# A change to a kernel

A Trainium2 kernel in raw Bass. Each change is traced through the code before it is run; then its result is given, and at the end why.

## The inputs

From the reference program:

~~~python
kernel_name = 'mk_vit_tower_d1_tok_img768_r4_f95233'
~~~

The reference program's inputs, by name, type and shape:

~~~text
x: float32 [64, 3, 96, 96]
L0_tok_proj_w: float32 [192, 768]
L0_tok_proj_b: float32 [192]
L0_tok_cls_token: float32 [1, 1, 192]
L0_tok_pos_embedding: float32 [1, 37, 192]
L0_attn_W_lin: float32 [576, 192]
L0_attn_b_lin: float32 [576]
L0_attn_conv_w: float32 [576, 1, 3]
L0_attn_conv_b: float32 [576]
L0_attn_W_out: float32 [192, 192]
L0_attn_b_out: float32 [192]
L0_attn_h_param: float32 [2, 192, 512]
L0_attn_win_b: float32 [1, 192, 1]
L0_attn_alphas: float32 [1, 192, 1]
L0_attn_Bmat: float32 [2, 1, 192, 1]
L0_ffn_weights_in: float32 [21, 192]
L0_ffn_weights_out: float32 [21, 192]
~~~

## The kernel

This version passes the check below.

~~~python
from contextlib import ExitStack
import numpy as np
import concourse.bass as bass
from concourse import mybir
F32 = mybir.dt.float32
ALU = mybir.AluOpType
ACT = mybir.ActivationFunctionType
AX_X = mybir.AxisListType.X
IMAGES = 64
CHANNELS_IN, SIDE, PATCH = 3, 96, 16
PATCHES = (SIDE // PATCH) ** 2
SEQ = PATCHES + 1
POS = 40
TILE_IMAGES = 3
ROWS = TILE_IMAGES * POS
TILES = -(-IMAGES // TILE_IMAGES)
SLOTS = TILES * TILE_IMAGES
D = 192
KDIM = CHANNELS_IN * PATCH * PATCH
KCH = KDIM // 128
GROUPS = 3
DG = D // GROUPS
ORDERS = 2
ZC = (ORDERS + 1) * D
ZCH = [(c, min(128, ZC - c)) for c in range(0, ZC, 128)]
EPS = 1e-5
MAXLEN = 512
NODES = 21
TREE = 31
BATCH = 4
STEPS = [list(range(t, min(t + BATCH, TILES))) for t in range(0, TILES, BATCH)]
COPIES = 10
BLK = 8
NBLK = DG // BLK
LATE = 4
HALVES = [sum(STEPS[:LATE], []), sum(STEPS[LATE:], [])]
def build(nc, xT, wproj, posb, wlinA, wlinB, convw, woutA, woutB, filt, fpar, lags, ident, wffi, wffo, out):
    ctx = ExitStack()
    with ctx:
        def sb(name, shape):
            return ctx.enter_context(nc.sbuf_tensor(name, shape, F32))
        def sem(name):
            return ctx.enter_context(nc.semaphore(name))
        bank = [ctx.enter_context(nc.psum_tensor(f"bank{i}", [128, 512], F32)) for i in range(8)]
        ident_sb = sb("ident_sb", [128, 128])
        wproj_sb = sb("wproj_sb", [128, KCH, D])
        posb_sb = sb("posb_sb", [ROWS, 2, D])
        pos_sb = sb("pos_sb", [ROWS, D])
        wlinA_sb = sb("wlinA_sb", [128, ZC])
        wlinB_sb = sb("wlinB_sb", [128, ZC])
        convw_sb = sb("convw_sb", [128, len(ZCH), 4])
        woutA_sb = sb("woutA_sb", [128, D])
        woutB_sb = sb("woutB_sb", [128, D])
        wffi_sb = sb("wffi_sb", [128, 2, NODES])
        wffo_sb = sb("wffo_sb", [128, D])
        neghalf = sb("neghalf", [ROWS, BATCH])
        xbuf = sb("xbuf", [128, BATCH, KCH * ROWS])
        h = sb("h", [ROWS, TILES, D])
        u = sb("u", [ROWS, 2 * BATCH, D])
        stats = sb("stats", [ROWS, 2, 6])
        mv = sb("mv", [ROWS, TILES, 2])
        vareps = sb("vareps", [ROWS, BATCH])
        rstd = sb("rstd", [ROWS, TILES])
        uTA = sb("uTA", [128, BATCH * ROWS])
        uTB = sb("uTB", [128, BATCH * ROWS])
        zc = sb("zc", [128, 2, len(ZCH), BATCH * ROWS])
        nmax = sb("nmax", [ROWS, TILES, ORDERS])
        esum = sb("esum", [ROWS, TILES, ORDERS])
        rsum = sb("rsum", [ROWS, TILES, ORDERS])
        stage = sb("stage", [ROWS, BATCH, GROUPS, ORDERS + 1, DG])
        X3 = sb("X3", [ROWS, SLOTS, ORDERS + 1, DG])
        filt_sb = sb("filt_sb", [128, 2, ORDERS, 2 * POS])
        fpar_sb = sb("fpar_sb", [128, 2, 4])
        lags_sb = sb("lags_sb", [128, POS])
        env = sb("env", [128, 2, POS])
        fabs = sb("fabs", [128, 2, ORDERS, POS])
        rnorm = sb("rnorm", [128, ORDERS, POS])
        ones_sb = sb("ones_sb", [128, 128])
        scratch = nc.dram_tensor("filter_rows", [2 * 128, ORDERS, COPIES * 2 * POS], F32, kind="Internal").ap()
        toep = [sb(f"toep{i}", [ROWS, DG, ROWS]) for i in range(ORDERS)]
        xflat = xbuf[:, :, :].rearrange("p a b -> p (a b)")
        zflat = zc[:, 0].rearrange("p a b -> p (a b)")
        ytmp = [zflat[0:ROWS, k * 512:(k + 1) * 512].rearrange("p (a b) -> p a b", a=BLK) for k in range(2)]
        vTA = [xflat[:, k * ROWS:(k + 1) * ROWS] for k in range(2)]
        vTB = [xflat[:, (2 + k) * ROWS:(3 + k) * ROWS] for k in range(2)]
        n2TA, n2TB = uTA, uTB
        tflat = toep[0][:, :, :].rearrange("p a b -> p (a b)")
        used = [0]
        def part(n):
            used[0] += n
            return tflat[:, used[0] - n:used[0]]
        act_ = [part(len(ts) * NODES).rearrange("p (t n) -> p t n", n=NODES) for ts in HALVES]
        sgn = [part(len(ts) * 15).rearrange("p (t n) -> p t n", n=15) for ts in HALVES]
        reach = [part(len(ts) * (TREE + 1)).rearrange("p (t n) -> p t n", n=TREE + 1) for ts in HALVES]
        coef = [part(len(ts) * (TREE + 1)).rearrange("p (t n) -> p t n", n=TREE + 1) for ts in HALVES]
        q = [part(len(ts) * 8).rearrange("p (t n) -> p t n", n=8) for ts in HALVES]
        last = [part(len(ts) * 6).rearrange("p (t n) -> p t n", n=6) for ts in HALVES]
        sums = [part(len(ts) * 2).rearrange("p (t n) -> p t n", n=2) for ts in HALVES]
        coefT = sb("coefT", [128, 2, BATCH * ROWS])
        w_first = sem("w_first")
        w_rest = sem("w_rest")
        w_late = sem("w_late")
        w_filt = sem("w_filt")
        x_in = [sem(f"x_in{k}") for k in range(BATCH)]
        const_ready = sem("const_ready")
        ones_ready = sem("ones_ready")
        pos_ready = sem("pos_ready")
        tok_ready = sem("tok_ready")
        h_ready = sem("h_ready")
        st_ready = sem("st_ready")
        mv_ready = sem("mv_ready")
        ve_ready = sem("ve_ready")
        rstd_ready = sem("rstd_ready")
        u_ready = sem("u_ready")
        uT_ready = sem("uT_ready")
        uT_copied = sem("uT_copied")
        z_ready = sem("z_ready")
        tap2_ready = sem("tap2_ready")
        tap1_ready = sem("tap1_ready")
        zc_ready = sem("zc_ready")
        xs_ready = sem("xs_ready")
        v_ready = sem("v_ready")
        max_ready = sem("max_ready")
        exp_ready = sem("exp_ready")
        rsum_ready = sem("rsum_ready")
        gate_ready = sem("gate_ready")
        vtok_ready = sem("vtok_ready")
        moved = [sem(f"moved{k}") for k in range(2)]
        env_exp = sem("env_exp")
        filt_step = sem("filt_step")
        norm_all = sem("norm_all")
        filt_saved = sem("filt_saved")
        toep_zero = sem("toep_zero")
        toep_in = [sem(f"toep_in{i}") for i in range(ORDERS)]
        y_ready = sem("y_ready")
        gated = sem("gated")
        v_added = sem("v_added")
        wout_ready = sem("wout_ready")
        vT_ready = sem("vT_ready")
        vT_copied = sem("vT_copied")
        o_ready = sem("o_ready")
        h2_ready = sem("h2_ready")
        st2_ready = sem("st2_ready")
        mv2_ready = sem("mv2_ready")
        ve2_ready = sem("ve2_ready")
        rstd2_ready = sem("rstd2_ready")
        n2_ready = sem("n2_ready")
        n2T_ready = sem("n2T_ready")
        n2T_copied = sem("n2T_copied")
        logit_ready = sem("logit_ready")
        gelu_ready = sem("gelu_ready")
        tree = sem("tree")
        coef_ready = sem("coef_ready")
        cT_ready = sem("cT_ready")
        cT_copied = sem("cT_copied")
        ffn_ready = sem("ffn_ready")
        out_ready = sem("out_ready")
        stored = sem("stored")
        BACK = {1: [0], 2: [1], 3: [2, 3]}
        def back(g, c):
            return [STEPS[g][k] for k in BACK.get(c, []) if 0 <= g and k < len(STEPS[g])]
        def at(g, k):
            return STEPS[g][k:k + 1] if 0 <= g < len(STEPS) and k >= 0 else []
        PAIRS = [[ts[k], ts[k + 1]] for ts in STEPS for k in range(0, len(ts), 2)]
        MOVES = GROUPS * TILE_IMAGES
        def f_bank(p):
            return bank[(3, 0, 1, 4)[p % 4]]
        def v_bank(t):
            return bank[1 if t % 2 else 7]
        def xs_bank(t):
            return bank[3 if t % 2 else 6]
        def tok_bank(t):
            return bank[t % 2 if t < 2 * BATCH else 0]
        block = ctx.enter_context(nc.Block())
        @block.sync
        def _(sp):
            sp.dma_start(wproj_sb[:, :, :], wproj).then_inc(w_first, 16)
            def load(t):
                if t >= BATCH:
                    sp.wait_ge(tok_ready, t - BATCH + 1)
                sp.dma_start(xbuf[:, t % BATCH, :], xT[t]).then_inc(x_in[t % BATCH], 16)
            load(0)
            sp.dma_start(posb_sb[:, :, :], posb).then_inc(w_first, 16)
            for t in STEPS[0][1:]:
                load(t)
            for dst, src in ((ident_sb[:, :], ident), (wlinA_sb[:, :], wlinA), (wlinB_sb[:, :], wlinB),
                             (convw_sb[:, :, :], convw)):
                sp.dma_start(dst, src).then_inc(w_rest, 16)
            for t in STEPS[1]:
                load(t)
            for dst, src in ((woutA_sb[:, :], woutA), (woutB_sb[:, :], woutB),
                             (wffi_sb[:, :, :], wffi), (wffo_sb[:, :], wffo)):
                sp.dma_start(dst, src).then_inc(w_late, 16)
            def move(p):
                sp.wait_ge(gate_ready, 2 * p + 2)
                sp.wait_ge(vtok_ready, 2 * p + 2)
                t0, s0 = 2 * p, (2 * p) % BATCH
                for j in range(TILE_IMAGES):
                    for g in range(GROUPS):
                        sp.dma_start(
                            X3[g * POS:(g + 1) * POS, TILE_IMAGES * t0 + j:TILE_IMAGES * (t0 + 1) + j + 1:TILE_IMAGES]
                            .rearrange("p b a d -> p b (a d)"),
                            stage[j * POS:(j + 1) * POS, s0:s0 + 2, g].rearrange("p t a d -> p t (a d)"),
                        ).then_inc(moved[p % 2], 16)
            for t in STEPS[2]:
                load(t)
            for g in range(len(STEPS)):
                ahead = STEPS[g + 3] if g + 3 < len(STEPS) else []
                for t in ahead[:3]:
                    load(t)
                move(STEPS[g][0] // 2)
                for t in ahead[3:]:
                    load(t)
                if len(STEPS[g]) > 2:
                    move(STEPS[g][2] // 2)
            for p in range(len(PAIRS)):
                sp.wait_ge(out_ready, p + 1)
                sp.dma_start(out[:, 2 * p:2 * p + 2, :], h[:, 2 * p:2 * p + 2, :]).then_inc(stored, 16)
            sp.wait_ge(stored, 16 * len(PAIRS))
        @block.gpsimd
        def _(pool):
            for dst, src in ((filt_sb[:, :, :, :], filt), (fpar_sb[:, :, :], fpar), (lags_sb[:, :], lags)):
                pool.dma_start(dst, src).then_inc(w_filt, 16)
            nc.gpsimd.memset(neghalf[:, :], -0.5).then_inc(const_ready, 1)
            nc.gpsimd.memset(zc[:, :, :, :], 0.0).then_inc(const_ready, 1)
            nc.gpsimd.memset(ones_sb[:, :], 1.0).then_inc(const_ready, 1)
            nc.gpsimd.memset(coefT[:, :, :], 0.0).then_inc(const_ready, 1)
            for i in range(ORDERS):
                nc.gpsimd.memset(toep[i][:, :, :], 0.0).then_inc(toep_zero, 1)
            def rsqrt(g, var, mv_sem, ve_sem, out_sem):
                ts = STEPS[g]
                pool.wait_ge(mv_sem, ts[-1] + 1)
                nc.gpsimd.tensor_scalar(vareps[:, 0:len(ts)], mv[:, ts[0]:ts[-1] + 1, 1], EPS, None, ALU.add).then_inc(ve_sem, 1)
                pool.wait_ge(ve_sem, g + 1)
                nc.gpsimd.tensor_tensor(rstd[:, ts[0]:ts[-1] + 1], vareps[:, 0:len(ts)], neghalf[:, 0:len(ts)],
                                        ALU.pow).then_inc(out_sem, 1)
            pool.wait_ge(const_ready, 4)
            rsqrt(0, mv, mv_ready, ve_ready, rstd_ready)
            rsqrt(1, mv, mv_ready, ve_ready, rstd_ready)
            pool.wait_ge(filt_step, 9)
            for c in range(2):
                for i in range(ORDERS):
                    pool.dma_start(
                        scratch[c * 128:(c + 1) * 128, i].rearrange("p (b l) -> p b l", b=COPIES),
                        filt_sb[:, c, i].unsqueeze(1).broadcast_to([128, COPIES, 2 * POS])).then_inc(filt_saved, 16)
            pool.wait_ge(filt_saved, 16 * 2 * ORDERS)
            pool.wait_ge(toep_zero, ORDERS)
            def shifts(i):
                copy, row, channel = 2 * POS, COPIES * 2 * POS, ORDERS * COPIES * 2 * POS
                for g in range(GROUPS):
                    for m0 in range(0, POS, COPIES):
                        src = bass.AP(scratch.tensor, g * DG * channel + i * row + POS - m0,
                                      [[copy - 1, COPIES], [channel, DG], [1, POS]])
                        pool.dma_start(toep[i][g * POS + m0:g * POS + m0 + COPIES, :, g * POS:(g + 1) * POS],
                                       src).then_inc(toep_in[i], 16)
            shifts(0)
            def softmax_scale(t):
                pool.wait_ge(exp_ready, 2 * t + 2)
                pool.wait_ge(rsum_ready, t + 1)
                for i in range(ORDERS):
                    s = stage[:, t % BATCH, :, i, :]
                    ins = nc.gpsimd.tensor_scalar(s, s, rsum[:, t, i:i + 1], None, ALU.mult)
                ins.then_inc(gate_ready, 1)
            for g in range(len(STEPS)):
                if g + 2 < len(STEPS):
                    rsqrt(g + 2, mv, mv_ready, ve_ready, rstd_ready)
                for t in STEPS[g]:
                    softmax_scale(t)
                if g == 1:
                    shifts(1)
            for g in range(len(STEPS)):
                rsqrt(g, mv, mv2_ready, ve2_ready, rstd2_ready)
        @block.scalar
        def _(act):
            def evac_T(src, pair, ready, copied, dstA, dstB):
                act.wait_ge(ready, pair + 1)
                c = (2 * pair % BATCH) * ROWS
                nc.scalar.copy(dstA[:, c:c + 2 * ROWS], src[0:128, 0:2 * ROWS]).then_inc(copied, 1)
                nc.scalar.copy(dstB[0:64, c:c + 2 * ROWS], src[0:64, 2 * ROWS:4 * ROWS]).then_inc(copied, 1)
            act.wait_ge(w_filt, 16 * 3)
            for c in range(2):
                nc.scalar.activation(env[:, c], lags_sb[:, :], ACT.Exp, scale=fpar_sb[:, c, 0:1]).then_inc(env_exp, 1)
            act.wait_ge(w_rest, 16 * 4)
            act.wait_ge(const_ready, 4)
            def last_tap(g, c):
                n = len(ZCH) * g + c
                m, imgs = ZCH[c][1], len(STEPS[g]) * TILE_IMAGES
                act.wait_ge(z_ready, n + 1)
                if g >= 2 and c == 0:
                    act.wait_ge(v_ready, STEPS[g - 1][0])
                dst = zc[0:m, g % 2, c, 0:imgs * POS].rearrange("p (b l) -> p b l", l=POS)[:, :, 0:SEQ]
                src = bank[4 + n % 2][0:m, 0:imgs * SEQ].rearrange("p (b l) -> p b l", l=SEQ)
                nc.scalar.activation(dst, src, ACT.Identity, bias=convw_sb[0:m, c, 3:4],
                                     scale=convw_sb[0:m, c, 2:3]).then_inc(tap2_ready, 1)
            def exponentials(t):
                act.wait_ge(max_ready, t + 1)
                if t >= BATCH:
                    p = (t - BATCH) // 2
                    act.wait_ge(moved[p % 2], 16 * MOVES * (p // 2 + 1))
                for i in range(ORDERS):
                    nc.scalar.activation(
                        stage[:, t % BATCH, :, i, :],
                        xs_bank(t)[0:ROWS, i * D:(i + 1) * D].rearrange("p (g d) -> p g d", g=GROUPS),
                        ACT.Exp, bias=nmax[:, t, i:i + 1], accum_out=esum[:, t, i:i + 1]).then_inc(exp_ready, 1)
            def u_evac(g):
                for p in range(STEPS[g][0] // 2, STEPS[g][-1] // 2 + 1):
                    evac_T(bank[2], p, uT_ready, uT_copied, uTA, uTB)
            u_evac(0)
            for g in range(len(STEPS) + 1):
                for c in range(len(ZCH)):
                    if g < len(STEPS):
                        last_tap(g, c)
                    for t in back(g - 1, c):
                        exponentials(t)
                if g + 1 < len(STEPS):
                    u_evac(g + 1)
            def vT_evac(t):
                act.wait_ge(vT_ready, t + 1)
                if t >= 2:
                    act.wait_ge(o_ready, t - 1)
                src = bank[t % 2][0:64, 0:3 * ROWS].rearrange("p (j g l) -> p g j l", g=GROUPS, j=TILE_IMAGES)
                for g, dst in enumerate((vTA[t % 2][0:64], vTA[t % 2][64:128], vTB[t % 2][0:64])):
                    nc.scalar.copy(dst.rearrange("p (j l) -> p j l", j=TILE_IMAGES), src[:, g]).then_inc(vT_copied, 1)
            def n2_evac(g):
                for p in range(STEPS[g][0] // 2, STEPS[g][-1] // 2 + 1):
                    evac_T(bank[2], p, n2T_ready, n2T_copied, n2TA, n2TB)
            def gelu(k):
                act.wait_ge(logit_ready, k + 1)
                n = len(HALVES[k])
                nc.scalar.activation(act_[k], bank[3 if k == 0 else 6][0:ROWS, 0:n * NODES].rearrange("p (t n) -> p t n", n=NODES),
                                     ACT.Gelu).then_inc(gelu_ready, 1)
            def c_evac(g):
                act.wait_ge(cT_ready, g + 1)
                if g >= 2:
                    act.wait_ge(ffn_ready, 2 * (g - 1))
                n = len(STEPS[g]) * ROWS
                nc.scalar.copy(coefT[0:NODES, g % 2, 0:n], bank[7][0:NODES, 0:n]).then_inc(cT_copied, 1)
            for g in range(len(STEPS)):
                for t in STEPS[g]:
                    vT_evac(t)
                if g >= 1:
                    n2_evac(g - 1)
                if g == LATE:
                    gelu(0)
            n2_evac(len(STEPS) - 1)
            gelu(1)
            for g in range(len(STEPS)):
                c_evac(g)
        @block.vector
        def _(dve):
            def tt(o, a, b, op):
                return nc.vector.tensor_tensor(o, a, b, op)
            nc.vector.memset(uTB[64:128, :], 0.0).then_inc(ones_ready, 1)
            dve.wait_ge(ones_ready, 1)
            nc.vector.memset(uTB[64:65, :], 1.0).then_inc(ones_ready, 1)
            dve.wait_ge(w_first, 32)
            tt(pos_sb[:, :], posb_sb[:, 0], posb_sb[:, 1], ALU.add).then_inc(pos_ready, 1)
            dve.wait_ge(pos_ready, 1)
            def moments(t, h_sem, st_sem, mv_sem):
                dve.wait_ge(h_sem, t + 1)
                nc.vector.bn_stats(stats[:, t % 2], h[:, t]).then_inc(st_sem, 1)
                dve.wait_ge(st_sem, t + 1)
                nc.vector.bn_aggr(mv[:, t], stats[:, t % 2]).then_inc(mv_sem, 1)
            def embed(t):
                dve.wait_ge(tok_ready, t + 1)
                tt(h[:, t], tok_bank(t)[0:ROWS, 0:D], pos_sb[:, :], ALU.add).then_inc(h_ready, 1)
                moments(t, h_ready, st_ready, mv_ready)
            def normalise(ts, rstd_sem, out_sem):
                for t in ts:
                    dve.wait_ge(rstd_sem, t // BATCH + 1)
                    nc.vector.tensor_scalar(u[:, t % (2 * BATCH)], h[:, t], mv[:, t, 0:1], rstd[:, t:t + 1],
                                            ALU.subtract, ALU.mult).then_inc(out_sem, 1)
            def first_taps(g, c):
                n = len(ZCH) * g + c
                m, imgs = ZCH[c][1], len(STEPS[g]) * TILE_IMAGES
                dst = zc[0:m, g % 2, c, 0:imgs * POS].rearrange("p (b l) -> p b l", l=POS)
                src = bank[4 + n % 2][0:m, 0:imgs * SEQ].rearrange("p (b l) -> p b l", l=SEQ)
                dve.wait_ge(tap2_ready, n + 1)
                nc.vector.scalar_tensor_tensor(dst[:, :, 1:SEQ], src[:, :, 0:SEQ - 1], convw_sb[0:m, c, 1:2],
                                               dst[:, :, 1:SEQ], ALU.mult, ALU.add).then_inc(tap1_ready, 1)
                dve.wait_ge(tap1_ready, n + 1)
                nc.vector.scalar_tensor_tensor(dst[:, :, 2:SEQ], src[:, :, 0:SEQ - 2], convw_sb[0:m, c, 0:1],
                                               dst[:, :, 2:SEQ], ALU.mult, ALU.add).then_inc(zc_ready, 1)
            def maxima_and_v(t):
                dve.wait_ge(xs_ready, t + 1)
                nc.vector.tensor_reduce(nmax[:, t, :], xs_bank(t)[0:ROWS, 0:2 * D].rearrange("p (a d) -> p a d", a=2),
                                        AX_X, ALU.max, negate=True).then_inc(max_ready, 1)
                dve.wait_ge(v_ready, t + 1)
                if t >= BATCH:
                    p = (t - BATCH) // 2
                    dve.wait_ge(moved[p % 2], 16 * MOVES * (p // 2 + 1))
                tt(stage[:, t % BATCH, :, ORDERS, :], v_bank(t)[0:ROWS, 0:D].rearrange("p (g d) -> p g d", g=GROUPS),
                   u[:, t % (2 * BATCH)].rearrange("p (g d) -> p g d", g=GROUPS), ALU.add).then_inc(vtok_ready, 1)
            def inverse_sums(t):
                dve.wait_ge(exp_ready, 2 * t + 2)
                nc.vector.reciprocal(rsum[:, t, :], esum[:, t, :]).then_inc(rsum_ready, 1)
            def filters():
                done = [0]
                def step(*made):
                    for ins in made:
                        ins.then_inc(filt_step, 1)
                        done[0] += 1
                    dve.wait_ge(filt_step, done[0])
                f = filt_sb[:, :, :, POS:POS + SEQ]
                fa = fabs[:, :, :, 0:SEQ]
                dve.wait_ge(w_filt, 16 * 3)
                dve.wait_ge(env_exp, 2)
                step(*(nc.vector.scalar_tensor_tensor(
                    f[:, c], env[:, c, 0:SEQ].unsqueeze(1).broadcast_to([128, ORDERS, SEQ]), fpar_sb[:, c, 1:2],
                    f[:, c], ALU.add, ALU.mult) for c in range(2)))
                step(nc.vector.tensor_scalar(fa.rearrange("p c i l -> p (c i) l"), f.rearrange("p c i l -> p (c i) l"), -1.0, None, ALU.mult))
                step(tt(fa.rearrange("p c i l -> p (c i) l"), fa.rearrange("p c i l -> p (c i) l"),
                        f.rearrange("p c i l -> p (c i) l"), ALU.max))
                dve.wait_ge(norm_all, 1)
                sums_ = bank[3][0:128, 0:ORDERS * SEQ].rearrange("p (i l) -> p i l", i=ORDERS)
                step(nc.vector.reciprocal(rnorm[:, :, 0:SEQ], sums_))
                step(*(tt(f[:, c], f[:, c], rnorm[:, :, 0:SEQ], ALU.mult) for c in range(2)))
                step(*(tt(f[:, c, :, 0:1], f[:, c, :, 0:1], fpar_sb[:, c, 2:4].unsqueeze(2), ALU.add) for c in range(2)))
            for t in STEPS[0]:
                embed(t)
            normalise(STEPS[0], rstd_ready, u_ready)
            for t in STEPS[1]:
                embed(t)
            filters()
            for g in range(len(STEPS) + 1):
                for c in range(len(ZCH)):
                    if g < len(STEPS):
                        first_taps(g, c)
                    for t in back(g - 1, c - 1):
                        inverse_sums(t)
                    for t in back(g - 1, c):
                        maxima_and_v(t)
                    for k in BACK.get(c, []):
                        for t in at(g + 1, k):
                            if t >= 2 * BATCH:
                                dve.wait_ge(vtok_ready, t - 2 * BATCH + 1)
                            normalise([t], rstd_ready, u_ready)
                    for t in at(g + 2, c) if c < 3 else []:
                        embed(t)
                for t in at(g + 2, 3):
                    embed(t)
            dve.wait_ge(w_late, 16 * 4)
            tt(woutA_sb[:, 0:128], woutA_sb[:, 0:128], ident_sb[:, :], ALU.add).then_inc(wout_ready, 1)
            tt(woutB_sb[0:64, 128:D], woutB_sb[0:64, 128:D], ident_sb[0:64, 0:64], ALU.add).then_inc(wout_ready, 1)
            for k in range(2):
                nc.vector.memset(vTB[k][64:128, :], 0.0).then_inc(wout_ready, 1)
            dve.wait_ge(wout_ready, 4)
            for k in range(2):
                nc.vector.memset(vTB[k][64:65, :], 1.0).then_inc(wout_ready, 1)
            n = 0
            for i in range(ORDERS):
                for k in range(NBLK):
                    dve.wait_ge(y_ready, n + 1)
                    gate = X3[:, 0:IMAGES, i, k * BLK:(k + 1) * BLK].rearrange("p b d -> p d b")
                    v = X3[:, 0:IMAGES, ORDERS, k * BLK:(k + 1) * BLK].rearrange("p b d -> p d b")
                    y = bank[[0, 1, 4, 5][n % 4]][0:ROWS, :].rearrange("p (d b) -> p d b", d=BLK)
                    tt(ytmp[n % 2], y, gate, ALU.mult).then_inc(gated, 1)
                    dve.wait_ge(gated, n + 1)
                    tt(v, v, ytmp[n % 2], ALU.add).then_inc(v_added, 1)
                    n += 1
            def residual(ts):
                for t in ts:
                    dve.wait_ge(o_ready, t + 1)
                    tt(h[:, t], bank[4 + t % 2][0:ROWS, 0:D], h[:, t], ALU.add).then_inc(h2_ready, 1)
                    moments(t, h2_ready, st2_ready, mv2_ready)
            steps = [0]
            def link(ins):
                ins.then_inc(tree, 1)
                steps[0] += 1
                dve.wait_ge(tree, steps[0])
            def walk(k):
                ts = HALVES[k]
                a, s, r, c, qq = act_[k], sgn[k], reach[k], coef[k], q[k]
                dve.wait_ge(gelu_ready, k + 1)
                logits = bank[3 if k == 0 else 6][0:ROWS, 0:len(ts) * NODES].rearrange("p (t n) -> p t n", n=NODES)
                link(nc.vector.tensor_scalar(s, logits[:, :, 0:15], 0.0, None, ALU.is_gt))
                nc.vector.tensor_copy(r[:, :, 2:3], s[:, :, 0:1])
                nc.vector.tensor_scalar(r[:, :, 1:2], s[:, :, 0:1], -1.0, 1.0, ALU.mult, ALU.add)
                link(tt(c[:, :, 2:3], a[:, :, 0:1], s[:, :, 0:1], ALU.mult))
                link(tt(c[:, :, 1:2], a[:, :, 0:1], c[:, :, 2:3], ALU.subtract))
                for lo, hi in ((1, 3), (3, 7), (7, 15)):
                    w = hi - lo
                    right = slice(2 * lo + 2, 2 * hi + 1, 2)
                    left = slice(2 * lo + 1, 2 * hi, 2)
                    tt(r[:, :, right], r[:, :, lo:hi], s[:, :, lo:hi], ALU.mult)
                    link(tt(qq[:, :, 0:w], r[:, :, lo:hi], a[:, :, lo:hi], ALU.mult))
                    tt(r[:, :, left], r[:, :, lo:hi], r[:, :, right], ALU.subtract)
                    link(tt(c[:, :, right], qq[:, :, 0:w], s[:, :, lo:hi], ALU.mult))
                    link(tt(c[:, :, left], qq[:, :, 0:w], c[:, :, right], ALU.subtract))
                nl = NODES - 1
                nc.vector.tensor_reduce(sums[k][:, :, 0:1], c[:, :, nl:TREE], AX_X, ALU.add)
                link(nc.vector.tensor_reduce(sums[k][:, :, 1:2], r[:, :, nl:TREE], AX_X, ALU.add))
                link(nc.vector.tensor_copy(r[:, :, nl:nl + 1], sums[k][:, :, 1:2]))
                link(tt(last[k], r[:, :, 15:NODES], a[:, :, 15:NODES], ALU.mult))
                link(nc.vector.tensor_reduce(sums[k][:, :, 1:2], last[k], AX_X, ALU.add))
                link(tt(sums[k][:, :, 0:1], sums[k][:, :, 0:1], sums[k][:, :, 1:2], ALU.add))
                link(nc.vector.scalar_tensor_tensor(c[:, :, nl:nl + 1], a[:, :, nl:nl + 1], 5.0,
                                                    sums[k][:, :, 0:1], ALU.mult, ALU.add))
                nc.vector.memset(c[:, :, 0:1], 0.0).then_inc(coef_ready, 1)
            for g in range(len(STEPS)):
                residual(STEPS[g][:1])
                if g >= 1:
                    if g >= 3:
                        dve.wait_ge(n2T_ready, STEPS[g - 3][-1] // 2 + 1)
                    normalise(STEPS[g - 1], rstd2_ready, n2_ready)
                residual(STEPS[g][1:])
            normalise(STEPS[-1], rstd2_ready, n2_ready)
            walk(0)
            walk(1)
            for p in range(len(PAIRS)):
                dve.wait_ge(ffn_ready, p + 1)
                tt(h[:, 2 * p:2 * p + 2].rearrange("p t d -> p (t d)"), f_bank(p)[0:ROWS, 0:2 * D],
                   h[:, 2 * p:2 * p + 2].rearrange("p t d -> p (t d)"), ALU.add).then_inc(out_ready, 1)
        @block.tensor
        def _(pe):
            mm = nc.tensor.matmul
            def embed(t):
                pe.wait_ge(x_in[t % BATCH], 16 * (t // BATCH + 1))
                if t >= 2 * BATCH:
                    pe.wait_ge(h_ready, t)
                elif t >= 2:
                    pe.wait_ge(h_ready, t - 1)
                for c in range(KCH):
                    ins = mm(tok_bank(t)[0:ROWS, 0:D], xbuf[:, t % BATCH, c * ROWS:(c + 1) * ROWS],
                             wproj_sb[:, c, :], start=(c == 0), stop=(c == KCH - 1))
                ins.then_inc(tok_ready, 1)
            def turn(p, src_sem, ready, copied):
                pe.wait_ge(src_sem, 2 * p + 2)
                if p:
                    pe.wait_ge(copied, 2 * p)
                for k in range(2):
                    s = u[:, (2 * p + k) % (2 * BATCH), :]
                    nc.tensor.transpose(bank[2][0:128, k * ROWS:(k + 1) * ROWS], s[:, 0:128], ident_sb[0:ROWS, 0:ROWS])
                for k in range(2):
                    s = u[:, (2 * p + k) % (2 * BATCH), :]
                    ins = nc.tensor.transpose(bank[2][0:64, (2 + k) * ROWS:(3 + k) * ROWS], s[:, 128:D],
                                              ident_sb[0:ROWS, 0:ROWS])
                ins.then_inc(ready, 1)
            def in_project(g, c):
                n = len(ZCH) * g + c
                (c0, m), imgs = ZCH[c], len(STEPS[g]) * TILE_IMAGES
                pe.wait_ge(uT_copied, STEPS[g][-1] + 1)
                if n >= 2:
                    pe.wait_ge(zc_ready, n - 1)
                dst = bank[4 + n % 2][0:m, 0:imgs * SEQ].rearrange("p (b l) -> p b l", l=SEQ)
                for w, src, rows, a in ((wlinA_sb, uTA, 128, True), (wlinB_sb, uTB, 128, False)):
                    rhs = src[0:rows, 0:imgs * POS].rearrange("p (b l) -> p b l", l=POS)[:, :, 0:SEQ]
                    ins = mm(dst, w[0:rows, c0:c0 + m], rhs, start=a, stop=not a)
                ins.then_inc(z_ready, 1)
            def turn_back(t):
                g = t // BATCH
                pe.wait_ge(zc_ready, len(ZCH) * (g + 1))
                if t >= 2:
                    pe.wait_ge(exp_ready, 2 * (t - 1))
                    pe.wait_ge(vtok_ready, t - 1)
                cols = slice((t % BATCH) * ROWS, (t % BATCH + 1) * ROWS)
                for c in range(3):
                    ins = nc.tensor.transpose(xs_bank(t)[0:ROWS, c * 128:(c + 1) * 128], zc[:, g % 2, c, cols], ident_sb[:, :])
                ins.then_inc(xs_ready, 1)
                nc.tensor.transpose(v_bank(t)[0:ROWS, 0:128], zc[:, g % 2, 3, cols], ident_sb[:, :])
                nc.tensor.transpose(v_bank(t)[0:ROWS, 128:D], zc[0:64, g % 2, 4, cols],
                                    ident_sb[0:64, 0:64]).then_inc(v_ready, 1)
            pe.wait_ge(w_first, 32)
            for t in STEPS[0]:
                embed(t)
            for t in STEPS[1]:
                embed(t)
            pe.wait_ge(filt_step, 4)
            pe.wait_ge(const_ready, 4)
            for c in range(2):
                ins = mm(bank[3][0:128, 0:ORDERS * SEQ].rearrange("p (i l) -> p i l", i=ORDERS), ones_sb[:, :],
                         fabs[:, c, :, 0:SEQ], start=(c == 0), stop=(c == 1))
            ins.then_inc(norm_all, 1)
            pe.wait_ge(w_rest, 16 * 4)
            pe.wait_ge(const_ready, 4)
            pe.wait_ge(ones_ready, 2)
            for p in range(2):
                turn(p, u_ready, uT_ready, uT_copied)
            for g in range(len(STEPS) + 1):
                for c in range(len(ZCH)):
                    if g < len(STEPS):
                        in_project(g, c)
                    for t in back(g - 1, c):
                        turn_back(t)
                    for t in at(g + 2, c) if c < 3 else []:
                        embed(t)
                for t in at(g + 1, 0):
                    turn(t // 2, u_ready, uT_ready, uT_copied)
                for t in at(g + 2, 3):
                    embed(t)
                for t in at(g + 1, 2):
                    turn(t // 2, u_ready, uT_ready, uT_copied)
            for k in range(2):
                n_pairs = len([p for p in range(len(PAIRS)) if p % 2 == k])
                pe.wait_ge(moved[k], 16 * MOVES * n_pairs)
            n = 0
            for i in range(ORDERS):
                pe.wait_ge(toep_in[i], 16 * GROUPS * POS // COPIES)
                for k in range(NBLK):
                    if n >= 4:
                        pe.wait_ge(gated, n - 3)
                    if i:
                        pe.wait_ge(v_added, k + 1)
                    for j in range(BLK):
                        d = k * BLK + j
                        ins = mm(bank[[0, 1, 4, 5][n % 4]][0:ROWS, j * IMAGES:(j + 1) * IMAGES], toep[i][:, d, :],
                                 X3[:, 0:IMAGES, ORDERS, d], start=True, stop=True)
                    ins.then_inc(y_ready, 1)
                    n += 1
            pe.wait_ge(v_added, n)
            pe.wait_ge(wout_ready, 6)
            def v_turn(t):
                if t >= 2:
                    pe.wait_ge(vT_copied, 3 * (t - 1))
                for j in range(TILE_IMAGES):
                    ins = nc.tensor.transpose(bank[t % 2][0:64, j * ROWS:(j + 1) * ROWS],
                                              X3[:, TILE_IMAGES * t + j, ORDERS, :], ident_sb[0:ROWS, 0:ROWS])
                ins.then_inc(vT_ready, 1)
            def project(t):
                pe.wait_ge(vT_copied, 3 * (t + 1))
                if t >= 2:
                    pe.wait_ge(h2_ready, t - 1)
                mm(bank[4 + t % 2][0:ROWS, 0:D], vTA[t % 2], woutA_sb[:, :], start=True, stop=False)
                mm(bank[4 + t % 2][0:ROWS, 0:D], vTB[t % 2], woutB_sb[:, :], start=False, stop=True).then_inc(o_ready, 1)
            def logits(g):
                for p in range(STEPS[g][0] // 2, STEPS[g][-1] // 2 + 1):
                    turn(p, n2_ready, n2T_ready, n2T_copied)
                pe.wait_ge(n2T_copied, STEPS[g][-1] + 1)
                half = 0 if g < LATE else 1
                for t in STEPS[g]:
                    o = (t - HALVES[half][0]) * NODES
                    dst = bank[3 if half == 0 else 6][0:ROWS, o:o + NODES]
                    c = (t % BATCH) * ROWS
                    mm(dst, n2TA[:, c:c + ROWS], wffi_sb[:, 0, :], start=True, stop=False)
                    ins = mm(dst, n2TB[:, c:c + ROWS], wffi_sb[:, 1, :], start=False, stop=True)
                if g in (LATE - 1, len(STEPS) - 1):
                    ins.then_inc(logit_ready, 1)
            def tree_out(g):
                ts = STEPS[g]
                half = 0 if g < LATE else 1
                pe.wait_ge(coef_ready, half + 1)
                if g:
                    pe.wait_ge(cT_copied, g)
                for n_, t in enumerate(ts):
                    ins = nc.tensor.transpose(bank[7][0:NODES, n_ * ROWS:(n_ + 1) * ROWS],
                                              coef[half][:, t - HALVES[half][0], 0:NODES], ident_sb[0:ROWS, 0:ROWS])
                ins.then_inc(cT_ready, 1)
                pe.wait_ge(cT_copied, g + 1)
                for k in range(0, len(ts), 2):
                    p = ts[k] // 2
                    if p >= 4:
                        pe.wait_ge(out_ready, p - 3)
                    for m in range(2):
                        ins = mm(f_bank(p)[0:ROWS, m * D:(m + 1) * D], coefT[:, g % 2, (k + m) * ROWS:(k + m + 1) * ROWS],
                                 wffo_sb[:, :], start=True, stop=True)
                    ins.then_inc(ffn_ready, 1)
            for g, ts in enumerate(STEPS):
                for t in ts:
                    v_turn(t)
                    if t:
                        project(t - 1)
                if g == len(STEPS) - 1:
                    project(TILES - 1)
                if g >= 1:
                    logits(g - 1)
            logits(len(STEPS) - 1)
            for g in range(len(STEPS)):
                tree_out(g)
_SHAPE_OUT = [ROWS, TILES, D]
def _laid_out(i):
    a = {k: np.asarray(v) for k, v in i.items()}
    side = SIDE // PATCH
    f = np.float32
    p = a["x"].reshape(IMAGES, CHANNELS_IN, side, PATCH, side, PATCH).transpose(0, 2, 4, 1, 3, 5)
    x = np.zeros((SLOTS, POS, KDIM), f)
    x[:IMAGES, 1:SEQ] = p.reshape(IMAGES, PATCHES, KDIM)
    xT = x.reshape(TILES, ROWS, KCH, 128).transpose(0, 3, 2, 1).reshape(TILES, 128, KCH * ROWS)
    wproj = a["L0_tok_proj_w"].T.reshape(KCH, 128, D).transpose(1, 0, 2)
    posb = np.zeros((TILE_IMAGES, POS, 2, D), f)
    posb[:, :SEQ, 0] = a["L0_tok_pos_embedding"][0]
    posb[:, 0, 1] = a["L0_tok_cls_token"][0, 0]
    posb[:, 1:SEQ, 1] = a["L0_tok_proj_b"]
    wl = a["L0_attn_W_lin"].T
    wlinB = np.zeros((128, ZC), f)
    wlinB[:64], wlinB[64] = wl[128:], a["L0_attn_b_lin"]
    cw = np.zeros((len(ZCH) * 128, 4), f)
    cw[:ZC, 0:3], cw[:ZC, 3] = a["L0_attn_conv_w"][:, 0], a["L0_attn_conv_b"]
    convw = cw.reshape(len(ZCH), 128, 4).transpose(1, 0, 2)
    wo = a["L0_attn_W_out"].T
    woutB = np.zeros((128, D), f)
    woutB[:64], woutB[64] = wo[128:], a["L0_attn_b_out"]
    filt = np.zeros((2 * 128, ORDERS, 2 * POS), f)
    filt[:D, :, POS:POS + SEQ] = a["L0_attn_h_param"][:, :, :SEQ].transpose(1, 0, 2)
    fpar = np.zeros((2 * 128, 4), f)
    fpar[:D, 0], fpar[:D, 1] = a["L0_attn_alphas"].reshape(D), a["L0_attn_win_b"].reshape(D)
    fpar[:D, 2:4] = a["L0_attn_Bmat"].reshape(ORDERS, D).T
    lags = np.zeros((128, POS), f)
    lags[:, :SEQ] = (np.arange(SEQ, dtype=f) / f(MAXLEN - 1)).astype(f)
    wi = np.zeros((256, NODES), f)
    wi[:D] = a["L0_ffn_weights_in"].T
    wffi = wi.reshape(2, 128, NODES).transpose(1, 0, 2)
    return dict(xT=xT, wproj=wproj, posb=posb.reshape(ROWS, 2, D), wlinA=wl[:128], wlinB=wlinB, convw=convw,
                woutA=wo[:128], woutB=woutB,
                filt=filt.reshape(2, 128, ORDERS, 2 * POS).transpose(1, 0, 2, 3),
                fpar=fpar.reshape(2, 128, 4).transpose(1, 0, 2), lags=lags, ident=np.eye(128, dtype=f), wffi=wffi, wffo=np.concatenate([a["L0_ffn_weights_out"], np.zeros((128 - NODES, D), f)]))
def kernel(**inputs):
    import concourse.bacc as bacc
    from concourse.bass_utils import run_bass_kernel_spmd
    nc = bacc.Bacc("TRN2", target_bir_lowering=False, num_devices=1)
    arrays, args = {}, []
    for name, a in _laid_out(inputs).items():
        a = np.ascontiguousarray(a)
        arrays[f"in_{name}"] = a
        args.append(nc.dram_tensor(f"in_{name}", a.shape, F32, kind="ExternalInput").ap())
    out = nc.dram_tensor("out_rows", _SHAPE_OUT, F32, kind="ExternalOutput").ap()
    build(nc, *args, out)
    r = run_bass_kernel_spmd(nc, [arrays], core_ids=[0])
    rows = r.results[0]["out_rows"].reshape(TILE_IMAGES, POS, TILES, D).transpose(2, 0, 1, 3)
    return rows.reshape(SLOTS, POS, D)[:IMAGES, :SEQ]
~~~

## The check

Each version is built for the chip and then run in the instruction-level simulator with its race detector on. The run must end, and the outputs must be finite and agree with the reference within bounds. A version can fail by a data race, a semaphore race, a deadlock, NaN or inf, wrong values, a read of memory that it has not written, or a refusal by the build. The simulator fills memory that was never written with NaN and refuses most reads of bytes that still belong to an earlier tile. The race detector takes semaphore waits and drains, with what follows from them, as order. Queue order serves between TensorE's matmuls and transposes, except in the row-tile case below; on another engine it does not order a compute instruction's write after an earlier compute instruction's read, whatever the distance. It also counts as data races, when nothing orders them, two engines on one PSUM bank and 32-partition quadrant, reads included; two matmuls from different row tiles of one tiling mode into one bank and quadrant; and two Pool instructions in which different Q7 cores both read or both write the same 16 partitions, the cores being counted from each operand's start partition. A wait on an engine's compute instruction covers its earlier compute instructions. Most reads of SBUF or PSUM bytes last written under another tensor's name are refused, padding included.

## Change 1, to the kernel above

~~~diff
--- before.py
+++ after.py
@@ -124,6 +124,7 @@
         exp_ready = sem("exp_ready")
         rsum_ready = sem("rsum_ready")
         gate_ready = sem("gate_ready")
+        gate_last = sem("gate_last")
         vtok_ready = sem("vtok_ready")
         moved = [sem(f"moved{k}") for k in range(2)]
         env_exp = sem("env_exp")
@@ -161,10 +162,18 @@
             return [STEPS[g][k] for k in BACK.get(c, []) if 0 <= g and k < len(STEPS[g])]
         def at(g, k):
             return STEPS[g][k:k + 1] if 0 <= g < len(STEPS) and k >= 0 else []
+        def pairs_of(g):
+            return list(range(STEPS[g][0] // 2, STEPS[g][-1] // 2 + 1))
+        def turned_after(g, k, n):
+            if n == 2:
+                return pairs_of(g) if k == 1 else []
+            return pairs_of(g)[k - 1:k] if k >= 1 else []
         PAIRS = [[ts[k], ts[k + 1]] for ts in STEPS for k in range(0, len(ts), 2)]
         MOVES = GROUPS * TILE_IMAGES
         def f_bank(p):
             return bank[(3, 0, 1, 4)[p % 4]]
+        def cT_bank(g):
+            return bank[5 if g % 2 else 7]
         def v_bank(t):
             return bank[1 if t % 2 else 7]
         def xs_bank(t):
@@ -192,7 +201,10 @@
                              (wffi_sb[:, :, :], wffi), (wffo_sb[:, :], wffo)):
                 sp.dma_start(dst, src).then_inc(w_late, 16)
             def move(p):
-                sp.wait_ge(gate_ready, 2 * p + 2)
+                if p < len(PAIRS) - 1:
+                    sp.wait_ge(gate_ready, 2 * p + 2)
+                else:
+                    sp.wait_ge(gate_last, 2)
                 sp.wait_ge(vtok_ready, 2 * p + 2)
                 t0, s0 = 2 * p, (2 * p) % BATCH
                 for j in range(TILE_IMAGES):
@@ -202,17 +214,8 @@
                             .rearrange("p b a d -> p b (a d)"),
                             stage[j * POS:(j + 1) * POS, s0:s0 + 2, g].rearrange("p t a d -> p t (a d)"),
                         ).then_inc(moved[p % 2], 16)
-            for t in STEPS[2]:
-                load(t)
-            for g in range(len(STEPS)):
-                ahead = STEPS[g + 3] if g + 3 < len(STEPS) else []
-                for t in ahead[:3]:
-                    load(t)
-                move(STEPS[g][0] // 2)
-                for t in ahead[3:]:
-                    load(t)
-                if len(STEPS[g]) > 2:
-                    move(STEPS[g][2] // 2)
+            for p in range(len(PAIRS)):
+                move(p)
             for p in range(len(PAIRS)):
                 sp.wait_ge(out_ready, p + 1)
                 sp.dma_start(out[:, 2 * p:2 * p + 2, :], h[:, 2 * p:2 * p + 2, :]).then_inc(stored, 16)
@@ -264,8 +267,9 @@
             for g in range(len(STEPS)):
                 if g + 2 < len(STEPS):
                     rsqrt(g + 2, mv, mv_ready, ve_ready, rstd_ready)
-                for t in STEPS[g]:
-                    softmax_scale(t)
+                if g < len(STEPS) - 1:
+                    for t in STEPS[g]:
+                        softmax_scale(t)
                 if g == 1:
                     shifts(1)
             for g in range(len(STEPS)):
@@ -305,6 +309,11 @@
             def u_evac(g):
                 for p in range(STEPS[g][0] // 2, STEPS[g][-1] // 2 + 1):
                     evac_T(bank[2], p, uT_ready, uT_copied, uTA, uTB)
+            def load(t):
+                act.wait_ge(tok_ready, t - BATCH + 1)
+                act.dma_start(xbuf[:, t % BATCH, :], xT[t]).then_inc(x_in[t % BATCH], 16)
+            for t in STEPS[2]:
+                load(t)
             u_evac(0)
             for g in range(len(STEPS) + 1):
                 for c in range(len(ZCH)):
@@ -312,8 +321,12 @@
                         last_tap(g, c)
                     for t in back(g - 1, c):
                         exponentials(t)
+                    for t in at(g + 3, c - 1) if 1 <= c <= 3 else []:
+                        load(t)
                 if g + 1 < len(STEPS):
                     u_evac(g + 1)
+                for t in at(g + 3, 3):
+                    load(t)
             def vT_evac(t):
                 act.wait_ge(vT_ready, t + 1)
                 if t >= 2:
@@ -321,9 +334,8 @@
                 src = bank[t % 2][0:64, 0:3 * ROWS].rearrange("p (j g l) -> p g j l", g=GROUPS, j=TILE_IMAGES)
                 for g, dst in enumerate((vTA[t % 2][0:64], vTA[t % 2][64:128], vTB[t % 2][0:64])):
                     nc.scalar.copy(dst.rearrange("p (j l) -> p j l", j=TILE_IMAGES), src[:, g]).then_inc(vT_copied, 1)
-            def n2_evac(g):
-                for p in range(STEPS[g][0] // 2, STEPS[g][-1] // 2 + 1):
-                    evac_T(bank[2], p, n2T_ready, n2T_copied, n2TA, n2TB)
+            def n2_evac(p):
+                evac_T(bank[2], p, n2T_ready, n2T_copied, n2TA, n2TB)
             def gelu(k):
                 act.wait_ge(logit_ready, k + 1)
                 n = len(HALVES[k])
@@ -334,15 +346,17 @@
                 if g >= 2:
                     act.wait_ge(ffn_ready, 2 * (g - 1))
                 n = len(STEPS[g]) * ROWS
-                nc.scalar.copy(coefT[0:NODES, g % 2, 0:n], bank[7][0:NODES, 0:n]).then_inc(cT_copied, 1)
-            for g in range(len(STEPS)):
-                for t in STEPS[g]:
+                nc.scalar.copy(coefT[0:NODES, g % 2, 0:n], cT_bank(g)[0:NODES, 0:n]).then_inc(cT_copied, 1)
+            for g, ts in enumerate(STEPS):
+                if g == LATE + 1:
+                    gelu(0)
+                for k, t in enumerate(ts):
                     vT_evac(t)
-                if g >= 1:
-                    n2_evac(g - 1)
-                if g == LATE:
-                    gelu(0)
-            n2_evac(len(STEPS) - 1)
+                    if g:
+                        for p in turned_after(g - 1, k, len(ts)):
+                            n2_evac(p)
+            for p in pairs_of(len(STEPS) - 1):
+                n2_evac(p)
             gelu(1)
             for g in range(len(STEPS)):
                 c_evac(g)
@@ -428,6 +442,12 @@
                         first_taps(g, c)
                     for t in back(g - 1, c - 1):
                         inverse_sums(t)
+                        if g == len(STEPS):
+                            dve.wait_ge(rsum_ready, t + 1)
+                            for i in range(ORDERS):
+                                e = stage[:, t % BATCH, :, i, :]
+                                ins = nc.vector.tensor_scalar(e, e, rsum[:, t, i:i + 1], None, ALU.mult)
+                            ins.then_inc(gate_last, 1)
                     for t in back(g - 1, c):
                         maxima_and_v(t)
                     for k in BACK.get(c, []):
@@ -623,8 +643,6 @@
                 mm(bank[4 + t % 2][0:ROWS, 0:D], vTA[t % 2], woutA_sb[:, :], start=True, stop=False)
                 mm(bank[4 + t % 2][0:ROWS, 0:D], vTB[t % 2], woutB_sb[:, :], start=False, stop=True).then_inc(o_ready, 1)
             def logits(g):
-                for p in range(STEPS[g][0] // 2, STEPS[g][-1] // 2 + 1):
-                    turn(p, n2_ready, n2T_ready, n2T_copied)
                 pe.wait_ge(n2T_copied, STEPS[g][-1] + 1)
                 half = 0 if g < LATE else 1
                 for t in STEPS[g]:
@@ -635,36 +653,44 @@
                     ins = mm(dst, n2TB[:, c:c + ROWS], wffi_sb[:, 1, :], start=False, stop=True)
                 if g in (LATE - 1, len(STEPS) - 1):
                     ins.then_inc(logit_ready, 1)
-            def tree_out(g):
-                ts = STEPS[g]
+            def c_turn(g):
                 half = 0 if g < LATE else 1
                 pe.wait_ge(coef_ready, half + 1)
-                if g:
-                    pe.wait_ge(cT_copied, g)
-                for n_, t in enumerate(ts):
-                    ins = nc.tensor.transpose(bank[7][0:NODES, n_ * ROWS:(n_ + 1) * ROWS],
+                if g >= 2:
+                    pe.wait_ge(cT_copied, g - 1)
+                for k, t in enumerate(STEPS[g]):
+                    ins = nc.tensor.transpose(cT_bank(g)[0:NODES, k * ROWS:(k + 1) * ROWS],
                                               coef[half][:, t - HALVES[half][0], 0:NODES], ident_sb[0:ROWS, 0:ROWS])
                 ins.then_inc(cT_ready, 1)
+            def tree_out(g):
                 pe.wait_ge(cT_copied, g + 1)
-                for k in range(0, len(ts), 2):
-                    p = ts[k] // 2
+                for k, p in enumerate(pairs_of(g)):
                     if p >= 4:
                         pe.wait_ge(out_ready, p - 3)
                     for m in range(2):
-                        ins = mm(f_bank(p)[0:ROWS, m * D:(m + 1) * D], coefT[:, g % 2, (k + m) * ROWS:(k + m + 1) * ROWS],
+                        ins = mm(f_bank(p)[0:ROWS, m * D:(m + 1) * D],
+                                 coefT[:, g % 2, (2 * k + m) * ROWS:(2 * k + m + 1) * ROWS],
                                  wffo_sb[:, :], start=True, stop=True)
                     ins.then_inc(ffn_ready, 1)
             for g, ts in enumerate(STEPS):
-                for t in ts:
+                for k, t in enumerate(ts):
                     v_turn(t)
                     if t:
                         project(t - 1)
-                if g == len(STEPS) - 1:
-                    project(TILES - 1)
-                if g >= 1:
+                    if t == TILES - 1:
+                        project(t)
+                    if g:
+                        for p in turned_after(g - 1, k, len(ts)):
+                            turn(p, n2_ready, n2T_ready, n2T_copied)
+                if g:
                     logits(g - 1)
+            for p in pairs_of(len(STEPS) - 1):
+                turn(p, n2_ready, n2T_ready, n2T_copied)
             logits(len(STEPS) - 1)
+            c_turn(0)
             for g in range(len(STEPS)):
+                if g + 1 < len(STEPS):
+                    c_turn(g + 1)
                 tree_out(g)
 _SHAPE_OUT = [ROWS, TILES, D]
 def _laid_out(i):
~~~

### Trace

Step 1. Hunks in order.
- New semaphore `gate_last`.
- Helpers `pairs_of`, `turned_after`, and `cT_bank` (bank 5 for odd steps, 7 for even).
- `move(p)` on SP: the last pair waits `gate_last >= 2` in place of `gate_ready`. SP loses its loads from tile 8 on and runs `move(0..10)` back to back.
- Pool no longer scales the last step.
- ACT gains `load` (xbuf, x_in, tok_ready) before `u_evac(0)` and inside the group loop.
- `n2_evac` takes a pair and runs between `vT_evac` calls; `gelu(0)` moves to the head of step 5; `c_evac` reads `cT_bank(g)`.
- DVE scales stage for the last step.
- PE: `turn` for n2 leaves `logits` and is interleaved; `tree_out` splits into `c_turn` and `tree_out`, with `c_turn` one step ahead.

Step 2. Constants: TILES = 22, STEPS = 0-3, 4-7, 8-11, 12-15, 16-19, 20-21 (six steps), 11 pairs, LATE = 4.

Step 3. Are all loads still issued once? SP does 0-7. ACT does `STEPS[2]` = 8-11 up front. In the loop, `at(g + 3, c - 1)` gives k = 0,1,2 at c = 1,2,3, and `at(g + 3, 3)` comes at the end. g = 0 gives 12-15, g = 1 gives 16-19, g = 2 gives 20 and 21 with k = 2,3 empty. From g = 3 on it is empty. Complete.

Step 4. Can ACT's early loads stall the start? `load(8..11)` waits tok_ready 5..8, that is, embeds 4-7. PE issues those before its wait on filt_step. `embed(7)` needs h_ready 6, from DVE `embed(5)`. DVE gets there through `normalise(STEPS[0])`, which needs Pool `rsqrt(0)`; Pool needs only its memsets and mv_ready. The env Exp that `filters()` needs is earlier on ACT. No cycle.

Step 5. Loop loads: the load of tile (g+3, c-1) needs the embed of (g+2, c-1). PE does that embed at index c-1, before `in_project(g, c)`, whose z_ready `last_tap(g, c)` has already awaited. For k = 3, PE runs `embed` of (g+2, 3) before the second `turn`, which `u_evac(g+1)` has awaited. The load is used by PE one iteration later. For g = 2, tile 20 waits tok_ready 17 = embed(16), done at PE g = 2, c = 0. No stall.

Step 6. x_in now takes increments from two queues. Can a wait be met by the wrong one? `load(8)` is issued after tok_ready 5, so after `embed(4)` passed `x_in[0] >= 32`. Each increment follows the previous wait, and the same chain orders xbuf's reads before the next write. vTA/vTB alias xbuf, but DVE has seen tok_ready 22 before its memsets, and ACT's writes follow vT_ready. Clean.

Step 7. Moves. `move(p+2)` shares `moved[p % 2]` with `move(p)`. It waits gate_ready 2p+6, hence `exponentials(2p+5)`, which awaited moved for pair p; vtok_ready covers the DVE waits likewise. For p = 10, `gate_last >= 2` follows exp_ready 44, and so `exponentials(20)` and `(21)`, which awaited moved[0] at 16*9*5. Ordered.

Step 8. DVE scaling at g = 6: `back(5, 1)` = [20] at c = 2, `back(5, 2)` = [21] at c = 3. `inverse_sums(t)` waits `exp_ready` 2t+2, then `rsum_ready` t+1 is awaited before the scalar operand is used. That wait matters: the Trainium skill's Vector page warns that a DVE statistic used as the next instruction's scalar is read stale without one. The increment sits on the second `tensor_scalar`, and a wait on it covers the first. Pool's g < 5 covers 0-19, so each tile is scaled once. Both operands start at partition 0, in SBUF.

Step 9. Does the missing Pool work free anything too early? Pool's second-round `rsqrt(0)` overwrites vareps after its own earlier `pow` read it. It waits mv2_ready 4 from DVE, which had already awaited rstd_ready 6. Ordered. gate_ready ends at 20, and the largest remaining wait is 2*9+2 = 20.

Step 10. Attention-out phase, step g = 1. PE k = 0: v_turn(4), project(3). k = 1: v_turn(5), project(4), turn(0). `turn(0)` needs n2_ready 2, from DVE `normalise(STEPS[0])` after `residual(4)`, which needs o_ready 5 from project(4): already issued. ACT k = 1: vT_evac(5) needs vT_ready 6 and o_ready 4, then n2_evac(0). k = 2: v_turn(6), project(5) (vT_copied 18, from vT_evac(5)), turn(1) needing n2T_copied 2. ACT agrees. `logits(0)` needs n2T_copied 4: two per pair, met.

Step 11. Step 5. `gelu(0)` first waits logit_ready 1, set by `logits(3)` at the end of PE step 4, which needs n2T_copied 16 from ACT step 4. Then vT_evac(20); PE project(19) needed vT_copied 60, supplied in step 4. At t = 21: v_turn(21), project(20), project(21) (vT_copied 66 from vT_evac(21), before n2_evac(8)), then turns 8 and 9 with n = 2, k = 1. `normalise(STEPS[4])` follows only residual(20). `turn(10)` follows residual(21). No cycle.

Step 12. Could n2_evac overwrite n2TA while logits still reads it? n2_evac(p) of step g-1 waits on a turn placed after `logits(g-2)` on PE; TensorE queue order and that wait cover the read. For n2_evac(10), turn(10) follows logits(4). u slots: `normalise(STEPS[-1])` reuses slots 4,5 of tiles 12,13, turned in PE step 4; DVE has awaited o_ready 22, later on PE. Ordered.

Step 13. Tree output. Bank 5 was last read by DVE residual(21), before coef_ready 1. `c_turn(2)` waits cT_copied 1 for bank 7, `c_turn(3)` waits 2 for bank 5. f_bank uses 3,0,1,4, disjoint from both; walk(1) reads bank 6; bank 3's last reader is walk(0), before coef_ready. c_evac(2) into coefT slot 0 waits ffn_ready 2, i.e. tree_out(0). PE order c_turn(2), tree_out(1), c_turn(3): tree_out(1) needs cT_copied 2, and c_evac(1) has no ffn wait.

Step 14. Later trips: c_evac(3) needs ffn_ready 4 (tree_out(1)), already issued. `c_turn(4)` needs coef_ready 2; DVE walk(1) needs gelu(1), which ACT runs before c_evac(0). tree_out(2) at p = 4 needs out_ready 1, from DVE after walk(1). tree_out(5): p = 10, out_ready 7, bank 1 last used by p = 6. Column index 2k+m equals the old k+m with stride two. No hang and no bank shared.

Step 15. Nothing found fails. The riskiest new access is ACT's reload of xbuf, closed by `act.wait_ge(tok_ready, t - BATCH + 1)`; next is the DVE scaling, closed by `dve.wait_ge(rsum_ready, t + 1)`. The forecast is a pass.

Verdict before the run: it passes the check (chance of passing: 92 in 100).

### Result

The version passed the check.

## Why change 1 passed

A near version failed with a semaphore race:

~~~text
SemaphoreRace: DVE (I-1247) increments semaphore 129:gate_ready from 20 to 21 and is not ordered after SP (I-174)'s wait for it >= 20, which can be met by Pool (I-360) (incremented it to 19), Pool (I-364) (incremented it to 20) and also by Pool (I-360) (incremented it to 19) and this update: on hardware the wait may pass after either.
~~~

From that version to this one:

~~~diff
--- before.py
+++ after.py
@@ -125,4 +125,5 @@
         rsum_ready = sem("rsum_ready")
         gate_ready = sem("gate_ready")
+        gate_last = sem("gate_last")
         vtok_ready = sem("vtok_ready")
         moved = [sem(f"moved{k}") for k in range(2)]
@@ -201,5 +202,8 @@
                 sp.dma_start(dst, src).then_inc(w_late, 16)
             def move(p):
-                sp.wait_ge(gate_ready, 2 * p + 2)
+                if p < len(PAIRS) - 1:
+                    sp.wait_ge(gate_ready, 2 * p + 2)
+                else:
+                    sp.wait_ge(gate_last, 2)
                 sp.wait_ge(vtok_ready, 2 * p + 2)
                 t0, s0 = 2 * p, (2 * p) % BATCH
@@ -444,5 +448,5 @@
                                 e = stage[:, t % BATCH, :, i, :]
                                 ins = nc.vector.tensor_scalar(e, e, rsum[:, t, i:i + 1], None, ALU.mult)
-                            ins.then_inc(gate_ready, 1)
+                            ins.then_inc(gate_last, 1)
                     for t in back(g - 1, c):
                         maxima_and_v(t)
~~~

The easiest place to break is the hand-over of the last scaling. Pool's `softmax_scale` now stops after tile 19, and DVE scales tiles 20 and 21. Each engine counts on its own semaphore: Pool raises `gate_ready` to 20, DVE raises `gate_last` to 2. So `move(9)`'s wait for `gate_ready` 20 can only mean that Pool has finished tiles 18 and 19, and `sp.wait_ge(gate_last, 2)` can only mean that DVE has finished 20 and 21.

The near version put `ins.then_inc(gate_ready, 1)` on the DVE scaling. Its message shows DVE taking the count from 20 to 21, unordered after SP's wait for 20. In the code, DVE's tile 20 needs `exp_ready` 42, and the ACT work behind that waits for pair 8's moves; none of it needs Pool's scaling of tile 19. Pool's 19 plus DVE's increment could therefore make 20, and `move(9)` could send tile 19 unscaled. That order is possible; no run shows it.

The deciding rule, as the message shows it, is that an increment which a wait did not count, but which could help to meet it in place of one that it counted, must be ordered after that wait or after the increments that it counted. In the starting kernel Pool alone raised `gate_ready`.

On a chip. No chip run of this version is shown, and a pass in the simulator leaves that open.

The trace in hindsight. The forecast was right. The deciding facts are in steps 7, 8 and 9: `gate_last` reaches 2 from DVE alone, each tile is scaled once, and `gate_ready` ends at 20, equal to the largest remaining wait.



The gap is that no step asked what the separate semaphore prevents; step 6 put that question to `x_in` only, and the closing step named `rsum_ready` and the xbuf reload instead. The pass settles, for the checker, the doubts on ACT's loads, the interleaved turns and banks 5 and 7. No step rested on left-out lines.

To carry over. When part of a counted series of work moves to a second engine, check whether an earlier wait on the shared semaphore could be met by the new engine's increment in place of one still owed by the first; a semaphore for each producer, as here, rules that out.
